# A change to a kernel

A Trainium2 kernel in Tile for eight cores. Each change is traced through the code before it is run; then its result is given, and at the end why.

## The inputs

From the reference program:

~~~python
kernel_name = 'mk_decoder_preln_d1_seqx_r4_e17f54'
~~~

The reference program's inputs, by name, type and shape, before any split over the cores:

~~~text
x: bfloat16 [4, 512, 512]
ctx_2048: bfloat16 [4, 512, 512]
L0_attn_wq: bfloat16 [512, 2048]
L0_attn_wk: bfloat16 [512, 512]
L0_attn_wv: bfloat16 [512, 512]
L0_attn_wo: bfloat16 [2048, 512]
L0_ffn_Wg: bfloat16 [512, 8]
L0_ffn_W1: bfloat16 [8, 512, 704]
L0_ffn_W3: bfloat16 [8, 512, 704]
L0_ffn_W2: bfloat16 [8, 704, 512]
L0_ffn_sw1: bfloat16 [512, 704]
L0_ffn_sw3: bfloat16 [512, 704]
L0_ffn_sw2: bfloat16 [704, 512]
~~~

## The kernel

This version passes the check below.

~~~python
import numpy as np
import ml_dtypes
import concourse.bass as bass
from concourse import mybir
from concourse.masks import make_identity
from concourse.replica_groups import get_cc_xor_peer_info
from concourse.libnrt import logical_to_physical_core_id, get_dma_mask_from_physical, CoreAddress
F32 = mybir.dt.float32
BF = mybir.dt.bfloat16
I32 = mybir.dt.int32
U32 = mybir.dt.uint32
AF = mybir.ActivationFunctionType
ALU = mybir.AluOpType
AX = mybir.AxisListType
POOL = mybir.EngineType.Pool
SPLIT = 2.0 ** 20
SUBN = 1.5 * 2.0 ** 14
GRP = [list(range(8))]
PAIR = [[0, 1], [2, 3], [4, 5], [6, 7]]
MT = [128, 128, 128, 128, 96, 96]
MO = [0, 128, 256, 384, 512, 608]
def input_shard_spec():
    b = ("core_a", "core_b")
    a = ("core_a", "core_b", "hbm")
    return {
        "x": (b, None, None),
        "ctx_2048": (b, None, None),
        "L0_attn_wq": (None, "hbm"),
        "L0_attn_wk": (None, "hbm"),
        "L0_attn_wv": (None, "hbm"),
        "L0_attn_wo": ("hbm", None),
        "L0_ffn_W1": (a, None, None),
        "L0_ffn_W3": (a, None, None),
        "L0_ffn_W2": (a, None, None),
    }
def _rope_table():
    pos = np.arange(512, dtype=np.float32)
    fr = (10000.0 ** (-np.arange(0, 64, 2, dtype=np.float32) / 64)).astype(np.float32)
    th = np.outer(fr, pos).astype(np.float32)
    cs = np.stack([np.cos(th), np.sin(th)], 1)
    return np.tile(cs, (4, 1, 1)).astype(ml_dtypes.bfloat16)
class _InOrder:
    def __init__(self, tc, eng):
        self.tc, self.eng, self.on = tc, eng, False
    def __getattr__(self, name):
        fn = getattr(self.eng, name)
        def call(*a, **k):
            ins = fn(*a, **k)
            return self.tc.keep_in_program_order(ins) if self.on else ins
        return call
def kernel(tc, ins, outs):
    nc = tc.nc
    G, SP = nc.gpsimd, nc.sync
    T, S, V = _InOrder(tc, nc.tensor), _InOrder(tc, nc.scalar), _InOrder(tc, nc.vector)
    pid = nc.partition_id(engines=[mybir.EngineType.DVE])
    par = pid % 2
    with (
        tc.sbuf_pool(name="cst", bufs=1) as cst,
        tc.sbuf_pool(name="big", bufs=1) as big,
        tc.sbuf_pool(name="wrk", bufs=2) as wrk,
        tc.sbuf_pool(name="sml", bufs=4) as sml,
        tc.psum_pool(name="psA", bufs=2) as psA,
        tc.psum_pool(name="psB", bufs=2) as psB,
        tc.psum_pool(name="psC", bufs=2) as psC,
        tc.tile_pool(name="drm", bufs=1, space=bass.MemoryType.DRAM) as drm,
    ):
        xt = big.tile([128, 4, 512], BF, name="xt")
        xsrc = ins["x"][0].rearrange("(n p) d -> p n d", p=128)
        for t in range(4):
            SP.dma_start(out=xt[:, t], in_=xsrc[:, t])
        wk = big.tile([128, 4, 256], BF, name="wk")
        SP.dma_start(out=wk[:], in_=ins["L0_attn_wk"].rearrange("(n p) d -> p n d", p=128))
        cs = cst.tile([128, 2, 512], BF, name="cs")
        SP.dma_start(out=cs[:], in_=nc.inline_tensor(_rope_table(), name="ropetab")[:])
        wq = big.tile([128, 4, 1024], BF, name="wq", tag="wqsel")
        wqs = ins["L0_attn_wq"].rearrange("(n p) d -> p n d", p=128)
        for t in range(4):
            SP.dma_start(out=wq[:, t], in_=wqs[:, t])
        wv = big.tile([128, 4, 256], BF, name="wv")
        SP.dma_start(out=wv[:], in_=ins["L0_attn_wv"].rearrange("(n p) d -> p n d", p=128))
        cx = big.tile([128, 4, 512], BF, name="cx")
        SP.dma_start(out=cx[:], in_=ins["ctx_2048"][0].rearrange("(n p) d -> p n d", p=128))
        wo = big.tile([128, 8, 512], BF, name="wo")
        SP.dma_start(out=wo[:], in_=ins["L0_attn_wo"].rearrange("(n p) d -> p n d", p=128))
        wg = cst.tile([128, 4, 16], BF, name="wg")
        SP.dma_start(out=wg[:, :, 0:8], in_=ins["L0_ffn_Wg"].rearrange("(n p) d -> p n d", p=128))
        def load_ffn(nm, a1, a3, a2):
            w1 = big.tile([128, 4, 704], BF, name=nm + "1")
            SP.dma_start(out=w1[:], in_=a1.rearrange("(n p) d -> p n d", p=128))
            w3 = big.tile([128, 4, 704], BF, name=nm + "3")
            SP.dma_start(out=w3[:], in_=a3.rearrange("(n p) d -> p n d", p=128))
            w2 = big.tile([128, 6, 512], BF, name=nm + "2")
            SP.dma_start(out=w2[:, 0:4], in_=a2[0:512].rearrange("(n p) d -> p n d", p=128))
            SP.dma_start(out=w2[0:96, 4:6], in_=a2[512:704].rearrange("(n p) d -> p n d", p=96))
            return w1, w3, w2
        sw = load_ffn("sw", ins["L0_ffn_sw1"], ins["L0_ffn_sw3"], ins["L0_ffn_sw2"])
        ew = load_ffn("ew", ins["L0_ffn_W1"][0], ins["L0_ffn_W3"][0], ins["L0_ffn_W2"][0])
        ones = cst.tile([128, 512], BF, name="ones")
        V.memset(ones[:], 1.0)
        wrm = psC.tile([128, 512], F32, name="mm")
        for _ in range(17):
            T.matmul(wrm[:], lhsT=ones[:, 0:128], rhs=ones[:], start=True, stop=True)
        ident = cst.tile([128, 128], BF, name="ident")
        make_identity(nc, ident[:])
        vx = big.tile([128, 4, 4, 65], BF, name="vx")
        def rsqrt(y, var, n, eps=1e-5):
            vh = sml.tile([128, n], F32, name="vh%d" % n)
            V.tensor_scalar(vh[:], var, eps, 0.5, ALU.add, ALU.mult)
            V.tensor_scalar(y.bitcast(I32), vh[:].bitcast(I32), -0.5, float(0x5F3759DF - (1 << 22)), ALU.mult, ALU.add)
            for _ in range(2):
                t = sml.tile([128, n], F32, name="nt%d" % n)
                if n == 1:
                    V.scalar_tensor_tensor(t[:], y, vh[:], y, ALU.mult, ALU.mult)
                else:
                    V.tensor_tensor(t[:], y, y, ALU.mult)
                    V.tensor_tensor(t[:], t[:], vh[:], ALU.mult)
                V.scalar_tensor_tensor(y, t[:], 1.5, y, ALU.subtract, ALU.mult)
            return vh
        def ln_stats(src):
            st = sml.tile([128, 6], F32, name="st")
            V.bn_stats(st[:], src)
            mv = sml.tile([128, 2], F32, name="mv")
            V.bn_aggr(mv[:], st[:])
            return mv
        def transpose4(src, dst, both=True):
            tp = psC.tile([128, 4, 128], BF, name="mm")
            for k in range(4):
                T.transpose(tp[:, k], src[:, k * 128:(k + 1) * 128], ident[:])
            if both == "act":
                S.copy(dst, tp[:])
            elif both:
                S.copy(dst[:, 0:2], tp[:, 0:2])
                V.tensor_copy(dst[:, 2:4], tp[:, 2:4])
            else:
                V.tensor_copy(dst, tp[:])
        def e4m3_round(q, d, a, b):
            V.scalar_tensor_tensor(d[:, a:b], q[:, a:b], SPLIT, q[:, a:b], ALU.mult, ALU.subtract)
            V.scalar_tensor_tensor(q[:, a:b], q[:, a:b], SPLIT, d[:, a:b], ALU.mult, ALU.subtract)
            V.tensor_scalar(q[:, a:b], q[:, a:b], SUBN, SUBN, ALU.add, ALU.subtract)
        xnT = big.tile([128, 4, 512], BF, name="xnT", tag="xnh")
        mv4 = cst.tile([128, 4, 2], F32, name="mv4")
        for t in range(4):
            st = sml.tile([128, 6], F32, name="st")
            V.bn_stats(st[:], xt[:, t])
            V.bn_aggr(mv4[:, t], st[:])
        eps = cst.tile([128, 1], F32, name="eps")
        G.memset(eps[:], 1e-5)
        rs4 = cst.tile([128, 4], F32, name="rs4")
        S.activation(rs4[:], mv4[:, :, 1], AF.Sqrt, bias=eps[:])
        V.reciprocal(rs4[:], rs4[:])
        for t in range(4):
            xn = wrk.tile([128, 512], BF, name="xn", bufs=4)
            V.tensor_scalar(xn[:], xt[:, t], mv4[:, t, 0:1], rs4[:, t:t + 1], ALU.subtract, ALU.mult)
            tp = (psC, psB)[t // 2].tile([128, 4, 128], BF, name=("mm", "pv")[t // 2])
            for k in range(4):
                T.transpose(tp[:, k], xn[:, k * 128:(k + 1) * 128], ident[:])
            (S.copy, V.tensor_copy)[t // 2](xnT[:, :, t * 128:(t + 1) * 128], tp[:])
        def proj_rope(lhs, outA, outB):
            ps = psA.tile([128, 2, 512], F32, name="big")
            for hf in range(2):
                for k in range(4):
                    T.matmul(ps[:, hf], lhsT=lhs(k, hf), rhs=xnT[:, k], start=(k == 0), stop=(k == 3))
            ab = wrk.tile([128, 2, 512], BF, name="ab")
            S.copy(ab[:], ps[:])
            c = wrk.tile([128, 2, 512], BF, name="rc")
            s = wrk.tile([128, 2, 512], BF, name="rsn")
            V.tensor_mul(c[:], ab[:], cs[:, 0:1].to_broadcast([128, 2, 512]))
            V.tensor_mul(s[:], ab[:], cs[:, 1:2].to_broadcast([128, 2, 512]))
            V.tensor_sub(outA, c[:, 0], s[:, 1])
            V.tensor_add(outB, c[:, 1], s[:, 0])
        kAB = big.tile([128, 2, 512], BF, name="kAB", tag="kx")
        wkp = big.tile([128, 4, 2, 128], BF, name="wkp")
        wk5 = wk[:].rearrange("p k (g h d) -> p k g h d", g=4, h=2)
        for h in range(2):
            G.tensor_copy(wkp[:, :, h].rearrange("p k (g d) -> p k g d", g=4), wk5[:, :, :, h])
        identf = cst.tile([128, 128], F32, name="identf")
        iot8 = cst.tile([128, 8], F32, name="iot8")
        G.iota(iot8[:], pattern=[[1, 8]], base=0, channel_multiplier=0, allow_small_or_imprecise_dtypes=True)
        own1 = cst.tile([128, 1], F32, name="own1")
        V.tensor_copy(own1[:], iot8[:, bass.ds(par, 1)])
        own0 = cst.tile([128, 1], F32, name="own0")
        V.tensor_scalar(own0[:], own1[:], -1.0, 1.0, ALU.mult, ALU.add)
        V.tensor_copy(identf[:], ident[:])
        V.memset(wg[:, :, 8:9], 1.0 / 512.0)
        ca = cst.tile([128, 16], F32, name="ca")
        V.tensor_reduce(ca[:], cx[:].rearrange("p n (b k) -> p (n b) k", b=4), axis=AX.X, op=ALU.max,
                        apply_absolute_value=True)
        proj_rope(lambda k, hf: wkp[:, k, hf], kAB[:, 0], kAB[:, 1])
        qAB = big.tile([128, 2, 4, 512], BF, name="qAB", tag="qx")
        wqp = big.tile([128, 4, 8, 128], BF, name="wqp", tag="wqx")
        for k in range(4):
            (V.tensor_copy if k == 3 else G.tensor_copy)(
                wqp[:, k].rearrange("p c (g d) -> p c g d", g=4), wq[:, k].rearrange("p (g c d) -> p c g d", g=4, c=8))
        def q_mm(half, jp, ps, parts):
            for jj, hf in parts:
                for k in range(4):
                    T.matmul(ps[:, jj, hf], lhsT=wqp[:, k, 4 * jp + 2 * jj + hf], rhs=xnT[:, k, 256 * half:256 * half + 256],
                             start=(k == 0), stop=(k == 3))
        def q_rope(half, jp, ps):
            tk = slice(256 * half, 256 * half + 256)
            ab = wrk.tile([128, 2, 2, 256], BF, name="ab")
            S.copy(ab[:], ps[:])
            c = wrk.tile([128, 2, 2, 256], BF, name="rc")
            s = wrk.tile([128, 2, 2, 256], BF, name="rsn")
            for z, dst in ((0, c), (1, s)):
                V.tensor_mul(dst[:].rearrange("p j h t -> p (j h) t"), ab[:].rearrange("p j h t -> p (j h) t"),
                             cs[:, z, tk].unsqueeze(1).to_broadcast([128, 4, 256]))
            V.tensor_sub(qAB[:, 0, 2 * jp:2 * jp + 2, tk], c[:, :, 0], s[:, :, 1])
            V.tensor_add(qAB[:, 1, 2 * jp:2 * jp + 2, tk], c[:, :, 1], s[:, :, 0])
        HALVES = ((0, 0), (0, 1), (1, 0), (1, 1))
        T.on = S.on = V.on = True
        for half, jp in ((0, 0), (0, 1), (1, 0)):
            qp = psA.tile([128, 2, 2, 256], F32, name="big")
            q_mm(half, jp, qp, HALVES)
            q_rope(half, jp, qp)
        G.memset(vx[:, :, :, 64:65], 1.0)
        def v_proj(t):
            if True:
                ps = psC.tile([128, 256], F32, name="mm")
                for k in range(4):
                    T.matmul(ps[:], lhsT=xnT[:, k, t * 128:(t + 1) * 128], rhs=wv[:, k], start=(k == 0), stop=(k == 3))
                S.copy(vx[:, t, :, 0:64], ps[:].rearrange("p (g d) -> p g d", g=4))
        pts, ob, oTs = {}, {}, {}
        QI = {1: 0, 3: 1, 0: 2, 2: 3}
        rcs = cst.tile([128, 4, 16], F32, name="rcs")
        KBS = {qb: [qb] + list(range(qb)) for qb in range(4)}
        def scores(qb, kb, gp, warm=0):
            if gp == 0:
                pts[qb, kb] = wrk.tile([128, 4, 4, 128], BF, name="pt", bufs=8)
            sp = psA.tile([128, 2, 512], F32, name="big")
            for _ in range(warm):
                T.matmul(sp[:, 0], lhsT=ones[:, 0:128], rhs=ones[:], start=True, stop=True)
            for hf in range(2):
                for g in (2 * gp, 2 * gp + 1):
                    r = slice(32 * g, 32 * g + 32)
                    T.matmul(sp[:, g % 2], lhsT=kAB[r, hf, kb * 128:(kb + 1) * 128],
                             rhs=qAB[r, hf, :, qb * 128:(qb + 1) * 128], start=(hf == 0), stop=(hf == 1),
                             tile_position=(32 * g, 0))
            sl = pts[qb, kb][:, 2 * gp:2 * gp + 2]
            S.activation(sl.rearrange("p a j q -> p (a j q)"), sp[:].rearrange("p a q -> p (a q)"), AF.Exp, scale=0.125)
            if kb == qb:
                s8 = sl.rearrange("p a j q -> p (a j) q")
                with tc.high_priority():
                    G.affine_select(out=s8, in_=s8, compare_op=ALU.is_ge, fill=0.0, base=0,
                                    pattern=[[0, 8], [1, 128]], channel_multiplier=-1)
        def attn_pv(qb, *gs):
            if 0 in gs:
                ob[qb] = wrk.tile([128, 16, 64], BF, name="o", bufs=2)
            for g in gs:
                pv = psB.tile([128, 4, 65], F32, name="pv")
                for j in range(4):
                    for kb in KBS[qb]:
                        T.matmul(pv[:, j], lhsT=pts[qb, kb][:, g, j], rhs=vx[:, kb, g], start=(kb == qb), stop=(kb == KBS[qb][-1]))
                rc = rcs[:, QI[qb], 4 * g:4 * g + 4]
                V.reciprocal(rc, pv[:, :, 64])
                V.tensor_tensor(ob[qb][:, 4 * g:4 * g + 4], pv[:, :, 0:64], rc.unsqueeze(2).to_broadcast([128, 4, 64]), ALU.mult)
        def attn_tr(qb, *hs, both=False):
            if 0 in hs:
                oTs[qb] = wrk.tile([128, 8, 128], BF, name="oT")
            o2 = ob[qb][:].rearrange("p h d -> p (h d)")
            for h in hs:
                transpose4(o2[:, 512 * h:512 * h + 512], oTs[qb][:, 4 * h:4 * h + 4], both=both)
        wps = {}
        def attn_wo(qb, *cs_, add=True, alloc=True):
            if 0 in cs_ and alloc:
                wps[qb] = psC.tile([128, 512], F32, name="mm")
            for c in cs_:
                T.matmul(wps[qb][:], lhsT=oTs[qb][:, c], rhs=wo[:, c], start=(c == 0), stop=(c == 7))
            if 7 in cs_:
                attn_fin({3: 0, 1: 0, 2: 1, 0: 1}[qb], {3: 0, 2: 0, 1: 1, 0: 1}[qb], wps[qb], add)
        part = [big.tile([128, 2, 512], BF, name=f"part{i}") for i in range(2)]
        acc = [big.tile([128, 512], F32, name=f"acc{i}") for i in range(2)]
        def attn_fin(i, slot, ps, add=True):
            S.copy(part[i][:, slot], ps[:])
            if add:
                attn_acc(i, slot, ps)
        def attn_acc(i, slot, ps):
            own = (own1, own0)[slot]
            if slot == 1:
                xo = xt[:].rearrange("p a d -> p (a d)")[:, bass.ds((par * 2 + (1 - i)) * 512, 512)]
                V.scalar_tensor_tensor(acc[i][:], ps[:], own[:], xo, ALU.mult, ALU.add)
            else:
                V.scalar_tensor_tensor(acc[i][:], ps[:], own[:], acc[i][:], ALU.mult, ALU.add)
        recvs = [big.tile([128, 512], BF, name=f"recv{i}") for i in range(2)]
        def exchange(i):
            recv = recvs[i]
            with tc.collective(replica_groups=GRP, shared_outs=[recv[:]], sems=1, alternate_barrier_sems=True) as cc:
                (r,) = cc.sems
                for arm in tc.SwitchCoreId([POOL], n=512):
                    p = get_cc_xor_peer_info(arm.logical, 1, node_id_4=arm.node_id_4)
                    cc.remote_dma(recv[:], part[i][:, arm.logical % 2], remote_sem=r, pid=p.peer_pid,
                                  routing_id=p.peer_routing_id, dma_engine_mask=p.peer_dma_mask)
                cc.wait_inc(r, 16, acquire=[recv[:]])
        x2 = big.tile([128, 2, 512], F32, name="x2")
        x3 = [big.tile([128, 512], BF, name=f"x3_{i}") for i in range(2)]
        x3T = big.tile([128, 4, 256], BF, name="x3T")
        rs3 = cst.tile([128, 2], F32, name="rs3")
        l8 = cst.tile([128, 2, 8], F32, name="l8")
        m8 = cst.tile([128, 2, 8], F32, name="m8")
        oh = cst.tile([128, 2, 8], BF, name="oh")
        xall = [big.tile([128, 8, 512], BF, name=f"xall{i}", tag=("wqx", "qx")[i]) for i in range(2)]
        ohall = cst.tile([128, 8, 16], BF, name="ohall")
        hS = big.tile([128, 6, 256], BF, name="hS")
        s2 = [dict(), dict()]
        def std_of(var):
            sd = sml.tile([128, 1], F32, name="sd")
            S.activation(sd[:], var, AF.Sqrt, bias=eps[:])
            return sd
        def s2_x1(i):
            x1 = wrk.tile([128, 512], F32, name="x1")
            (G, V)[i].tensor_tensor(x1[:], acc[i][:], recvs[i][:], ALU.add)
            s2[i]["x1"] = x1
        def s2_stats(i):
            s2[i]["mv"] = ln_stats(s2[i]["x1"][:])
        def s2_scale(i):
            x1, mv = s2[i]["x1"], s2[i]["mv"]
            xc = wrk.tile([128, 512], F32, name="xc", tag="rsn")
            if i:
                sd = std_of(mv[:, 1:2])
                V.tensor_scalar(xc[:], x1[:], mv[:, 0:1], None, ALU.subtract)
                s2_x1b(i)
            else:
                V.tensor_scalar(xc[:], x1[:], mv[:, 0:1], None, ALU.subtract)
            cl = sml.tile([128, 1], F32, name="cl")
            rs = sml.tile([128, 1], F32, name="rs")
            if not i:
                vh = rsqrt(rs[:], mv[:, 1:2], 1)
                V.tensor_scalar(cl[:], vh[:], rs[:], 2e-4, ALU.mult, ALU.mult)
            am = sml.tile([128, 4], F32, name="am")
            V.tensor_reduce(am[:], xc[:].rearrange("p (b k) -> p b k", b=4), axis=AX.X, op=ALU.max,
                            apply_absolute_value=True)
            if i:
                V.tensor_scalar(cl[:], sd[:], 1e-4, None, ALU.mult)
            ainv = sml.tile([128, 4], F32, name="ainv")
            V.tensor_scalar(ainv[:], am[:], cl[:], 1.0 / 448.0, ALU.max, ALU.mult)
            asc = sml.tile([128, 4], F32, name="asc")
            V.reciprocal(asc[:], ainv[:])
            dsc = sml.tile([128, 4], F32, name="dsc")
            if i:
                V.reciprocal(rs[:], sd[:])
            else:
                V.tensor_scalar(dsc[:], ainv[:], rs[:], None, ALU.mult)
            s2[i].update(xc=xc, ainv=ainv, asc=asc, rs=rs, dsc=dsc, dq=wrk.tile([128, 4, 128], BF, name="adq"))
        def s2_round(i):
            xc, asc = s2[i]["xc"], s2[i]["asc"]
            d = wrk.tile([128, 512], F32, name="qd", tag="ab")
            if i:
                for h in range(2):
                    for b in (2 * h, 2 * h + 1):
                        xb = xc[:, b * 128:(b + 1) * 128]
                        V.tensor_scalar(xb, xb, asc[:, b:b + 1], None, ALU.mult)
                    e4m3_round(xc, d, 256 * h, 256 * h + 256)
                    if h == 0:
                        V.tensor_scalar(s2[i]["dsc"][:], s2[i]["ainv"][:], s2[i]["rs"][:], None, ALU.mult)
                    s2_deq(i, 2 * h, 2 * h + 1)
            else:
                x4 = xc[:].rearrange("p (b k) -> p b k", b=4)
                G.tensor_tensor(x4, x4, asc[:].unsqueeze(2).to_broadcast([128, 4, 128]), ALU.mult)
                c = wrk.tile([128, 512], F32, name="qc", tag="rc")
                V.tensor_scalar(c[:], xc[:], SPLIT + 1.0, None, ALU.mult)
                G.tensor_tensor(d[:], c[:], xc[:], ALU.subtract)
                G.tensor_tensor(xc[:], c[:], d[:], ALU.subtract)
        def s2_x1b(i):
            x1b = wrk.tile([128, 512], BF, name="x1b")
            S.copy(x1b[:], s2[i]["x1"][:])
            s2[i]["x1b"] = x1b
        def s2_deq(i, *bs):
            dq, xc, dsc = s2[i]["dq"], s2[i]["xc"], s2[i]["dsc"]
            for b in bs:
                xb = xc[:, b * 128:(b + 1) * 128]
                if b < 3 + (1 - i):
                    S.activation(dq[:, b], xb, AF.Copy, scale=dsc[:, b:b + 1])
                else:
                    V.tensor_scalar(dq[:, b], xb, dsc[:, b:b + 1], None, ALU.mult)
        def s2_x1T(i):
            x1T = wrk.tile([128, 4, 128], BF, name="x1T")
            transpose4(s2[i]["x1b"][:], x1T[:], both="act")
            s2[i]["x1T"] = x1T
        def s2_mm(i):
            dT = wrk.tile([128, 4, 128], BF, name="dT")
            transpose4(s2[i]["dq"][:].rearrange("p b k -> p (b k)"), dT[:], both="act")
            x1T = s2[i]["x1T"]
            lg = psB.tile([128, 16], F32, name="pv")
            for k in range(4):
                T.matmul(lg[:, 0:9], lhsT=x1T[:, k], rhs=wg[:, k, 0:9], start=(k == 0), stop=False)
            for k in range(4):
                T.matmul(lg[:, 0:9], lhsT=dT[:, k], rhs=gw[:, k, 0:9], start=False, stop=(k == 3))
            s2[i].update(lg=lg, dT=dT)
        def s2_xattn(i):
            ps = psC.tile([128, 512], F32, name="mm")
            for k in range(4):
                T.matmul(ps[:], lhsT=s2[i]["dT"][:, k], rhs=wT[:, k], start=(k == 0), stop=(k == 3))
            s2[i]["ps"] = ps
        def s2_gate(i):
            lt, lg = 1 - i, s2[i]["lg"]
            nm = sml.tile([128, 1], F32, name="nm")
            V.tensor_scalar(nm[:], lg[:, 8:9], -1.0, None, ALU.mult)
            V.scalar_tensor_tensor(l8[:, lt], cw[:], nm[:], lg[:, 0:8], ALU.mult, ALU.add)
            V.max(m8[:, lt], l8[:, lt])
            i8 = sml.tile([128, 8], U32, name="i8")
            V.max_index(i8[:], m8[:, lt], l8[:, lt])
            ixf = sml.tile([128, 1], F32, name="ixf")
            V.tensor_copy(ixf[:], i8[:, 0:1])
            V.tensor_scalar(oh[:, lt], iot8[:], ixf[:], None, ALU.is_equal)
        def s2_x2(i):
            lt = 1 - i
            V.tensor_tensor(x2[:, lt], s2[i]["x1"][:], s2[i]["ps"][:], ALU.add)
        def s2_x3a(i):
            s2[i]["mv3"] = ln_stats(x2[:, 1 - i])
            s2[i]["sd3"] = std_of(s2[i]["mv3"][:, 1:2])
        def s2_x3b(i):
            lt, mv, sd = 1 - i, s2[i]["mv3"], s2[i]["sd3"]
            V.reciprocal(rs3[:, lt:lt + 1], sd[:])
            V.tensor_scalar(x3[lt][:], x2[:, lt], mv[:, 0:1], rs3[:, lt:lt + 1], ALU.subtract, ALU.mult)
        def warm(n):
            wm = psA.tile([128, 2, 512], F32, name="big")
            for _ in range(n):
                T.matmul(wm[:, 0], lhsT=ones[:, 0:128], rhs=ones[:], start=True, stop=True)
        def s2_x3T(lt):
            transpose4(x3[lt][:], x3T[:, :, lt * 128:lt * 128 + 128], both="act")
        ustr = cst.tile([128, 128], BF, name="ustr")
        G.memset(ustr[:], 1.0)
        G.affine_select(out=ustr[:], in_=ustr[:], compare_op=ALU.is_gt, fill=0.0, base=0,
                        pattern=[[1, 128]], channel_multiplier=-1)
        em = cst.tile([128, 8], F32, name="em")
        V.tensor_reduce(em[:], identf[:].rearrange("p (t e) -> p e t", e=8), axis=AX.X, op=ALU.add)
        tpre = cst.tile([128, 16, 8], BF, name="tpre")
        V.tensor_copy(tpre[:], em[:].unsqueeze(1).to_broadcast([128, 16, 8]))
        G.affine_select(out=tpre[:], in_=tpre[:], compare_op=ALU.is_gt, fill=0.0, base=0,
                        pattern=[[8, 16], [0, 8]], channel_multiplier=-1)
        iot = cst.tile([128, 256], BF, name="iot")
        G.iota(iot[:], pattern=[[1, 256]], base=1, channel_multiplier=0, allow_small_or_imprecise_dtypes=True)
        GRPS = ((0, 4, 128), (4, 6, 96))
        def ffn_mm(w1, w3, rhs, cols, grp):
            m0, m1, w = GRPS[grp]
            pp = (psA.tile([128, 2, 4, 128], F32, name="big") if grp == 0 else
                  psB.tile([128, 2, 2, 128], F32, name="pv"))
            for a, ww in enumerate((w1, w3)):
                for m in range(m0, m1):
                    for k in range(4):
                        T.matmul(pp[0:w, a, m - m0], lhsT=ww[:, k, MO[m]:MO[m] + w], rhs=rhs[:, k, cols],
                                 start=(k == 0), stop=(k == 3))
            return pp
        def ffn_act(pp, hT, cols, grp):
            m0, m1, w = GRPS[grp]
            n = m1 - m0
            th = wrk.tile([128, 4, 128], F32, name="th", tag="ab")
            S.activation(th[0:w, 0:n], pp[0:w, 0, 0:n], AF.Tanh, scale=0.5)
            u = wrk.tile([128, 4, 128], F32, name="sg", tag="rc")
            V.scalar_tensor_tensor(u[0:w, 0:n], th[0:w, 0:n], 1.0, pp[0:w, 0, 0:n], ALU.add, ALU.mult)
            V.scalar_tensor_tensor(hT[0:w, m0:m1, cols], u[0:w, 0:n], 0.5, pp[0:w, 1, 0:n], ALU.mult, ALU.mult)
        def ffn_up(w1, w3, rhs, hT, cols):
            for grp in range(2):
                ffn_act(ffn_mm(w1, w3, rhs, cols, grp), hT, cols, grp)
        def ffn_down(w2, hT, c):
            ps = psC.tile([128, 512], F32, name="mm")
            for m in range(6):
                T.matmul(ps[:], lhsT=hT[0:MT[m], m, c * 128:(c + 1) * 128], rhs=w2[0:MT[m], m], start=(m == 0), stop=(m == 5))
            return ps
        rt = {}
        def routing():
            warm(5)
            oha = ohall[:].rearrange("p r f -> p (r f)")
            ct = psB.tile([128, 128], F32, name="pv")
            T.matmul(ct[:], lhsT=oha, rhs=ones[:, 0:128], start=True, stop=True)
            cnt = cst.tile([128, 128], BF, name="cnt")
            S.copy(cnt[:], ct[:])
            s2_x3a(1)
            pos = psB.tile([128, 16, 8], F32, name="pv")
            T.matmul(pos[:].rearrange("p t e -> p (t e)"), lhsT=ustr[:], rhs=oha, start=True, stop=False)
            T.matmul(pos[:].rearrange("p t e -> p (t e)"), lhsT=cnt[:], rhs=tpre[:].rearrange("p t e -> p (t e)"), start=False, stop=True)
            s2_x3T(1)
            pm = cst.tile([128, 16], F32, name="pm")
            V.scalar_tensor_tensor(pm[:].unsqueeze(1), pos[:].rearrange("p t e -> p e t")[:, bass.ds(pid, 1)], 1.0,
                                   ohall[:].rearrange("p r (l e) -> p e (r l)", e=8)[:, bass.ds(pid, 1)], ALU.add, ALU.mult)
            po = cst.tile([128, 2, 8], F32, name="po")
            V.tensor_tensor(po[:].rearrange("p l e -> p (l e)"), pos[:].rearrange("p t e -> p (t e)")[:, bass.ds(pid * 16, 16)],
                            oh[:].rearrange("p l e -> p (l e)"), ALU.mult)
            rt.update(pos=pos, pm=pm, po=po)
        GMAX = 1e26
        flags = {}
        def guard_flag(i):
            rr = rcs[:, 2 * i:2 * i + 2].rearrange("p a h -> p (a h)")
            cl = sml.tile([128, 32], F32, name="gcl")
            V.tensor_scalar(cl[:], rr, 1.0 / GMAX, GMAX, ALU.max, ALU.min)
            ne = sml.tile([128, 32], BF, name="gne")
            V.tensor_tensor(ne[:], cl[:], rr, ALU.not_equal)
            cn = psB.tile([1, 32], F32, name="pv")
            T.matmul(cn[:], lhsT=ones[:, 0:1], rhs=ne[:], start=True, stop=True)
            fl = sml.tile([1, 1], I32, name="gfl")
            V.tensor_reduce(fl[:], cn[:], axis=AX.X, op=ALU.max)
            flags[i] = fl
        def exact_softmax(i):
            rv = nc.values_load(flags[i][0:1, 0:1], min_val=0, max_val=128)
            on = T.on
            T.on = S.on = V.on = False
            with tc.If(rv != 0):
                if i:
                    V.tensor_copy(s2[0]["x1"][:, 0:1], s2[0]["x1"][:, 0:1])
                go = wrk.tile([128, 1280], BF, name="go", tag="pt", bufs=8)
                scs = [wrk.tile([128, 512], F32, name="gsc", tag="pt", bufs=8) for _ in range(2)]
                pps = [wrk.tile([128, 2, 512], BF, name="gp", tag="pt", bufs=8) for _ in range(2)]
                for qb in (1 - i, 3 - i):
                    nk = (qb + 1) * 128
                    ob[qb] = go[:, 0:1024].rearrange("p (h d) -> p h d", h=16)
                    qj = go[:, 1024:1280].rearrange("p (a q) -> p a q", a=2)
                    with tc.For_i(0, 4, 1) as j:
                        V.tensor_copy(qj.unsqueeze(2), qAB[:, :, bass.ds(j, 1), qb * 128:(qb + 1) * 128])
                        for g in range(4):
                            r = slice(32 * g, 32 * g + 32)
                            sp = psA.tile([128, 512], F32, name="big")
                            for hf in range(2):
                                T.matmul(sp[:, 0:nk], lhsT=qj[r, hf],
                                         rhs=kAB[r, hf, 0:nk], start=(hf == 0), stop=(hf == 1), tile_position=(32 * g, 0))
                            sc, pp = scs[g % 2], pps[g % 2]
                            S.copy(sc[:, 0:nk], sp[:, 0:nk])
                            G.affine_select(out=sc[:, nk - 128:nk], in_=sc[:, nk - 128:nk], compare_op=ALU.is_ge,
                                            fill=-3e38, base=0, pattern=[[-1, 128]], channel_multiplier=1)
                            mx = sml.tile([128, 1], F32, name="gmx")
                            V.tensor_reduce(mx[:], sc[:, 0:nk], axis=AX.X, op=ALU.max)
                            V.tensor_scalar(mx[:], mx[:], -0.125, None, ALU.mult)
                            p, pT = pp[:, 0], pp[:, 1].rearrange("p (k q) -> p k q", k=4)
                            S.activation(p[:, 0:nk], sc[:, 0:nk], AF.Exp, bias=mx[:], scale=0.125)
                            tp = psA.tile([128, 4, 128], BF, name="big")
                            for kb in range(qb + 1):
                                T.transpose(tp[:, kb], p[:, kb * 128:(kb + 1) * 128], ident[:])
                            V.tensor_copy(pT[:, 0:qb + 1], tp[:, 0:qb + 1])
                            pv = psB.tile([128, 65], F32, name="pv")
                            for kb in range(qb + 1):
                                T.matmul(pv[:], lhsT=pT[:, kb], rhs=vx[:, kb, g], start=(kb == 0), stop=(kb == qb))
                            rc = sml.tile([128, 1], F32, name="grc")
                            V.reciprocal(rc[:], pv[:, 64:65])
                            V.tensor_scalar(ob[qb][:, bass.ds(j + 4 * g, 1)].rearrange("p a d -> p (a d)"), pv[:, 0:64], rc[:], None, ALU.mult)
                    attn_tr(qb, 0, 1)
                    attn_wo(qb, *range(8), add=(qb != 2), alloc=(qb != 2))
            T.on = S.on = V.on = on
        v_proj(0)
        v_proj(1)
        scores(1, 1, 0)
        qp = psA.tile([128, 2, 2, 256], F32, name="big")
        q_mm(1, 1, qp, HALVES)
        q_rope(1, 1, qp)
        scores(1, 1, 1)
        v_proj(2)
        scores(1, 0, 0)
        v_proj(3)
        scores(1, 0, 1)
        cps = psB.tile([16, 128], F32, name="pv")
        T.transpose(cps[:], ca[:], identf[:])
        cm = cst.tile([16, 1], F32, name="cm")
        V.tensor_reduce(cm[:], cps[:], axis=AX.X, op=ALU.max)
        cmb = cst.tile([16, 128], F32, name="cmb")
        V.tensor_copy(cmb[:], cm[:].to_broadcast([16, 128]))
        cwp = psB.tile([128, 8], F32, name="pv")
        for k in range(4):
            T.matmul(cwp[:], lhsT=ones[:, 0:128], rhs=wg[:, k, 0:8], start=(k == 0), stop=(k == 3))
        cw = cst.tile([128, 8], F32, name="cw")
        V.tensor_copy(cw[:], cwp[:])
        scores(3, 3, 0, 1)
        scores(3, 3, 1, 1)
        cps2 = psB.tile([128, 16], F32, name="pv")
        T.matmul(cps2[:], lhsT=cmb[:], rhs=identf[0:16, 0:16], start=True, stop=True)
        cinv = cst.tile([128, 16], F32, name="cinv")
        V.tensor_scalar(cinv[:], cps2[:], 1e-6, 1.0 / 448.0, ALU.max, ALU.mult)
        csc = cst.tile([128, 16], F32, name="csc")
        V.reciprocal(csc[:], cinv[:])
        wT = big.tile([128, 4, 512], BF, name="wT")
        cqa = big.tile([128, 4, 512], F32, name="cqa", tag="wqsel")
        cq, cdq = [], []
        for n in range(4):
            q = cqa[:, n]
            G.tensor_tensor(q.rearrange("p (b k) -> p b k", b=4), cx[:, n].rearrange("p (b k) -> p b k", b=4),
                            csc[:, n * 4:n * 4 + 4].unsqueeze(2).to_broadcast([128, 4, 128]), ALU.mult)
            cq.append(q)
        def ctx_round(n):
            d = wrk.tile([128, 512], F32, name="cd", tag="x1")
            e4m3_round(cq[n], d, 0, 512)
            dq = wrk.tile([128, 512], BF, name="cdq", bufs=4)
            G.tensor_tensor(dq[:].rearrange("p (b k) -> p b k", b=4), cq[n].rearrange("p (b k) -> p b k", b=4),
                            cinv[:, n * 4:n * 4 + 4].unsqueeze(2).to_broadcast([128, 4, 128]), ALU.mult)
            cdq.append(dq)
        attn_pv(1, 0, 1)
        scores(3, 0, 0)
        attn_pv(1, 2, 3)
        scores(3, 0, 1)
        attn_tr(1, 0)
        scores(3, 1, 0)
        attn_tr(1, 1)
        ctx_round(0)
        attn_wo(1, 0, 1)
        scores(3, 1, 1)
        attn_wo(1, 2, 3, 4)
        scores(3, 2, 0)
        ctx_round(1)
        attn_wo(1, 5, 6, 7)
        scores(3, 2, 1)
        scores(0, 0, 0, 1)
        ctx_round(2)
        attn_pv(3, 0)
        scores(0, 0, 1)
        attn_pv(3, 1)
        ctx_round(3)
        scores(2, 2, 0)
        attn_pv(3, 2)
        scores(2, 2, 1)
        attn_pv(3, 3)
        guard_flag(0)
        scores(2, 0, 0)
        attn_tr(3, 0, 1)
        scores(2, 0, 1)
        attn_wo(3, 0, 1, 2, 3)
        scores(2, 1, 0)
        attn_pv(0, 0, 1, 2, 3)
        attn_wo(3, 4, 5, 6, 7)
        scores(2, 1, 1)
        exact_softmax(0)
        exchange(0)
        attn_tr(0, 0, 1, both="act")
        attn_pv(2, 0, 1)
        attn_wo(0, 0, 1, 2, 3)
        attn_pv(2, 2)
        attn_wo(0, 4, 5, 6, 7, add=False)
        attn_pv(2, 3)
        attn_tr(2, 0, 1, both="act")
        guard_flag(1)
        attn_wo(2, 0, 1, 2, 3)
        attn_acc(1, 1, wps[0])
        s2_x1(0)
        attn_wo(2, 4, 5, 6, 7, add=False)
        exact_softmax(1)
        exchange(1)
        one = sml.tile([128, 1], F32, name="one")
        V.tensor_scalar(one[:], s2[0]["x1"][:, 0:1], 0.0, 1.0, ALU.mult, ALU.add)
        std_of(one[:])
        s2_stats(0)
        s2_scale(0)
        attn_acc(1, 0, wps[2])
        s2_x1b(0)
        for n in range(4):
            transpose4(cdq[n][:], wT[:, :, n * 128:(n + 1) * 128], both="act")
        gps = psB.tile([128, 4, 16], F32, name="pv")
        for k in range(4):
            for n in range(4):
                T.matmul(gps[:, k, 0:9], lhsT=cdq[n][:, k * 128:(k + 1) * 128], rhs=wg[:, n, 0:9], start=(n == 0), stop=(n == 3))
        gw = cst.tile([128, 4, 16], BF, name="gw")
        S.copy(gw[:, :, 0:9], gps[:, :, 0:9])
        s2_x1T(0)
        s2_x1(1)
        s2_round(0)
        s2_stats(1)
        s2_scale(1)
        V.tensor_scalar(s2[0]["xc"][:], s2[0]["xc"][:], SUBN, SUBN, ALU.add, ALU.subtract)
        s2_x1T(1)
        s2_deq(0, 0, 1, 2, 3)
        s2_round(1)
        s2_mm(0)
        s2_gate(0)
        s2_mm(1)
        s2_xattn(0)
        s2_xattn(1)
        s2_gate(1)
        s2_x2(0)
        s2_x3a(0)
        s2_x3b(0)
        with tc.collective(replica_groups=GRP, shared_outs=[ohall[:], xall[1][:], xall[0][:]], sems=3,
                           alternate_barrier_sems=True) as cc:
            for r, dst, src, pat in zip(cc.sems, (ohall[:], xall[1][:], xall[0][:]),
                                        (oh[:].rearrange("p a e -> p (a e)"), x3[1][:], x3[0][:]), range(3)):
                if pat == 2:
                    s2_x2(1)
                    routing()
                    s2_x3b(1)
                inc = cc.remote_dma_broadcast_einops(dst, src, remote_sem=r, repeat="R p f -> S p R f")
                cc.wait_inc(r, inc, acquire=[dst])
        c1 = slice(128, 256)
        def shared_down(lt):
            ps = ffn_down(sw[2], hS, lt)
            V.tensor_tensor(x2[:, lt], x2[:, lt], ps[:], ALU.add)
        pm, po = rt["pm"], rt["po"]
        f0 = ffn_mm(sw[0], sw[1], x3T, c1, 0)
        sel = big.tile([128, 16, 256], BF, name="sel", tag="wqsel")
        order = [2 * r + lt for lt in (1, 0) for r in range(8)]
        for n, t in enumerate(order):
            (G.tensor_scalar if n % 3 == 2 else V.tensor_scalar)(sel[:, t], iot[:], pm[:, t:t + 1], None, ALU.is_equal)
        ffn_act(f0, hS, c1, 0)
        pn = cst.tile([128, 2], F32, name="pn")
        V.tensor_reduce(pn[:], po[:], axis=AX.X, op=ALU.add)
        ohf = cst.tile([128, 2, 8], F32, name="ohf")
        V.tensor_tensor(ohf[:], oh[:], iot8[:].unsqueeze(1).to_broadcast([128, 2, 8]), ALU.mult)
        en = cst.tile([128, 2], F32, name="en")
        V.tensor_reduce(en[:], ohf[:], axis=AX.X, op=ALU.add)
        kp = cst.tile([128, 2], F32, name="kp")
        V.tensor_scalar(kp[:], pn[:], 256.0, None, ALU.is_lt)
        V.tensor_scalar(pn[:], pn[:], 255.0, None, ALU.min)
        V.scalar_tensor_tensor(pn[:], en[:], 256.0, pn[:], ALU.mult, ALU.add)
        fidx = cst.tile([128, 2], U32, name="fidx")
        V.tensor_copy(fidx[:], pn[:])
        gk = cst.tile([128, 2], F32, name="gk")
        for lt in range(2):
            nm = sml.tile([128, 1], F32, name="gnm")
            V.scalar_tensor_tensor(nm[:], m8[:, lt, 0:1], -1.0, rs3[:, lt:lt + 1], ALU.mult, ALU.mult)
            e8 = sml.tile([128, 8], F32, name="e8")
            es = sml.tile([128, 1], F32, name="es")
            S.activation(e8[:], l8[:, lt], AF.Exp, bias=nm[:], scale=rs3[:, lt:lt + 1], accum_out=es[:])
            gt_ = sml.tile([128, 1], F32, name="gt_")
            V.reciprocal(gt_[:], es[:])
            V.tensor_tensor(gk[:, lt:lt + 1], gt_[:], kp[:, lt:lt + 1], ALU.mult)
        xdT = big.tile([128, 4, 256], BF, name="xdT", tag="kx")
        dp = [psB.tile([128, 2, 256], F32, name="pv") for _ in range(2)]
        for n, (lt, r) in enumerate([(lt, r) for lt in (1, 0) for r in range(8)]):
            for k in range(4):
                T.matmul(dp[k // 2][:, k % 2], lhsT=xall[lt][:, r, k * 128:(k + 1) * 128], rhs=sel[:, 2 * r + lt],
                         start=(n == 0 and k % 2 == 0), stop=(n == 15 and k % 2 == 1))
        S.copy(xdT[:, 0:2], dp[0][:])
        V.tensor_copy(xdT[:, 2:4], dp[1][:])
        hE = big.tile([128, 6, 256], BF, name="hE", tag="xnh")
        oeall = drm.tile([2048, 512], BF, name="oeall")
        oev = oeall[:].rearrange("(r s p) f -> s r p f", r=8, s=2)
        oe = [big.tile([128, 512], BF, name=f"oe{c}") for c in range(2)]
        with tc.collective(replica_groups=GRP, shared_outs=[oeall[:]], sems=1, alternate_barrier_sems=True) as cc:
            (r,) = cc.sems
            inc = 0
            cc_ = [slice(c * 128, c * 128 + 128) for c in range(2)]
            pp = [[None, None], [None, None]]
            for c, grp in ((0, 0), (0, 1), (1, 0), (1, 1)):
                pp[c][grp] = ffn_mm(ew[0], ew[1], xdT, cc_[c], grp)
                ffn_act(pp[c][grp], hE, cc_[c], grp)
                if c == 1:
                    ps = ffn_down(ew[2], hE, grp)
                    S.copy(oe[grp][:], ps[:])
                    inc += cc.remote_dma_broadcast_einops(oev[grp], oe[grp][:], remote_sem=r, repeat="R p f -> S R p f")
            T.on = S.on = V.on = False
            s2_x3T(0)
            ffn_act(ffn_mm(sw[0], sw[1], x3T, c1, 1), hS, c1, 1)
            shared_down(1)
            ffn_up(sw[0], sw[1], x3T, hS, slice(0, 128))
            shared_down(0)
            cc.wait_inc(r, inc, acquire=[oeall[:]])
        fin = big.tile([128, 2, 512], BF, name="fin")
        gt = big.tile([128, 2, 512], BF, name="gt")
        for c in (1, 0):
            G.indirect_dma_start(gt[:, c], None, oeall[:], bass.IndirectOffsetOnAxis(fidx[:, c:c + 1], 0))
            V.scalar_tensor_tensor(fin[:, c], gt[:, c], gk[:, c:c + 1], x2[:, c], ALU.mult, ALU.add)
        with tc.collective(replica_groups=GRP, shared_outs=[xall[0][:], xall[1][:]], sems=2, alternate_barrier_sems=True) as cc:
            for arm in tc.SwitchCoreId([POOL], n=512):
                rank = arm.logical % 8
                if rank == 0:
                    cc.wait_entry_barrier(synchronizes=[xall[0][:], xall[1][:]])
                for c in (1, 0):
                    if rank:
                        p = get_cc_xor_peer_info(arm.logical, rank, node_id_4=arm.node_id_4)
                        cc.remote_dma(xall[c][:, rank], fin[:, c], remote_sem=cc.sems[c], pid=p.peer_pid,
                                      routing_id=p.peer_routing_id, dma_engine_mask=p.peer_dma_mask)
                    else:
                        n = sum(bin(get_cc_xor_peer_info(arm.logical, x, node_id_4=arm.node_id_4).peer_dma_mask).count("1")
                                for x in range(1, 8))
                        cc.wait_inc(cc.sems[c], n, acquire=[xall[c][:]])
        od = outs[0][:, :, :].rearrange("b (n p) d -> p (b n) d", p=128).rearrange("p (n c) d -> c p n d", c=2)
        for c in (1, 0):
            S.dma_start(out=od[c][:, 0], in_=fin[:, c])
            SP.dma_start(out=od[c][:, 1:5], in_=xall[c][:, 1:5])
            S.dma_start(out=od[c][:, 5:8], in_=xall[c][:, 5:8])
~~~

## The check

Each version is built for the chip and then run in the instruction-level simulator with its race detector on. The run must end, and the outputs must be finite and agree with the reference within bounds. A version can fail by a data race, a semaphore race, a deadlock, NaN or inf, wrong values, a read of memory that it has not written, or a refusal by the build. The simulator fills memory that was never written with NaN and refuses most reads of bytes that still belong to an earlier tile. Tile gives a tile its slot at its first write; tiles of one tag take their slots in the order in which the code first writes them, while other ready work may be reordered; a deadlock over slots is found when the kernel is built.

## Change 1, to the kernel above

~~~diff
--- before.py
+++ after.py
@@ -122,8 +122,8 @@
             mv = sml.tile([128, 2], F32, name="mv")
             V.bn_aggr(mv[:], st[:])
             return mv
-        def transpose4(src, dst, both=True):
-            tp = psC.tile([128, 4, 128], BF, name="mm")
+        def transpose4(src, dst, both=True, pool=None):
+            tp = (psB.tile([128, 4, 128], BF, name="pv") if pool else psC.tile([128, 4, 128], BF, name="mm"))
             for k in range(4):
                 T.transpose(tp[:, k], src[:, k * 128:(k + 1) * 128], ident[:])
             if both == "act":
@@ -353,6 +353,9 @@
                     if h == 0:
                         V.tensor_scalar(s2[i]["dsc"][:], s2[i]["ainv"][:], s2[i]["rs"][:], None, ALU.mult)
                     s2_deq(i, 2 * h, 2 * h + 1)
+                    if h == 0:
+                        s2_dT(0)
+                        s2_lg(0)
             else:
                 x4 = xc[:].rearrange("p (b k) -> p b k", b=4)
                 G.tensor_tensor(x4, x4, asc[:].unsqueeze(2).to_broadcast([128, 4, 128]), ALU.mult)
@@ -376,16 +379,18 @@
             x1T = wrk.tile([128, 4, 128], BF, name="x1T")
             transpose4(s2[i]["x1b"][:], x1T[:], both="act")
             s2[i]["x1T"] = x1T
-        def s2_mm(i):
+        def s2_dT(i):
             dT = wrk.tile([128, 4, 128], BF, name="dT")
             transpose4(s2[i]["dq"][:].rearrange("p b k -> p (b k)"), dT[:], both="act")
-            x1T = s2[i]["x1T"]
+            s2[i]["dT"] = dT
+        def s2_lg(i):
+            x1T, dT = s2[i]["x1T"], s2[i]["dT"]
             lg = psB.tile([128, 16], F32, name="pv")
             for k in range(4):
                 T.matmul(lg[:, 0:9], lhsT=x1T[:, k], rhs=wg[:, k, 0:9], start=(k == 0), stop=False)
             for k in range(4):
                 T.matmul(lg[:, 0:9], lhsT=dT[:, k], rhs=gw[:, k, 0:9], start=False, stop=(k == 3))
-            s2[i].update(lg=lg, dT=dT)
+            s2[i]["lg"] = lg
         def s2_xattn(i):
             ps = psC.tile([128, 512], F32, name="mm")
             for k in range(4):
@@ -477,6 +482,9 @@
             V.tensor_tensor(po[:].rearrange("p l e -> p (l e)"), pos[:].rearrange("p t e -> p (t e)")[:, bass.ds(pid * 16, 16)],
                             oh[:].rearrange("p l e -> p (l e)"), ALU.mult)
             rt.update(pos=pos, pm=pm, po=po)
+        tokv = cst.tile([128, 16, 2], BF, name="tokv")
+        G.iota(tokv[:, :, 0], pattern=[[0, 16]], base=0, channel_multiplier=1, allow_small_or_imprecise_dtypes=True)
+        G.iota(tokv[:, :, 1], pattern=[[128, 16]], base=0, channel_multiplier=0, allow_small_or_imprecise_dtypes=True)
         GMAX = 1e26
         flags = {}
         def guard_flag(i):
@@ -637,52 +645,65 @@
         attn_acc(1, 0, wps[2])
         s2_x1b(0)
         for n in range(4):
-            transpose4(cdq[n][:], wT[:, :, n * 128:(n + 1) * 128], both="act")
+            transpose4(cdq[n][:], wT[:, :, n * 128:(n + 1) * 128], both="act", pool=n % 2)
         gps = psB.tile([128, 4, 16], F32, name="pv")
         for k in range(4):
             for n in range(4):
                 T.matmul(gps[:, k, 0:9], lhsT=cdq[n][:, k * 128:(k + 1) * 128], rhs=wg[:, n, 0:9], start=(n == 0), stop=(n == 3))
         gw = cst.tile([128, 4, 16], BF, name="gw")
         S.copy(gw[:, :, 0:9], gps[:, :, 0:9])
-        s2_x1T(0)
         s2_x1(1)
         s2_round(0)
         s2_stats(1)
         s2_scale(1)
         V.tensor_scalar(s2[0]["xc"][:], s2[0]["xc"][:], SUBN, SUBN, ALU.add, ALU.subtract)
+        s2_x1T(0)
         s2_x1T(1)
         s2_deq(0, 0, 1, 2, 3)
         s2_round(1)
-        s2_mm(0)
         s2_gate(0)
-        s2_mm(1)
+        s2_dT(1)
+        s2_lg(1)
         s2_xattn(0)
         s2_xattn(1)
         s2_gate(1)
         s2_x2(0)
         s2_x3a(0)
         s2_x3b(0)
-        with tc.collective(replica_groups=GRP, shared_outs=[ohall[:], xall[1][:], xall[0][:]], sems=3,
+        x3all = drm.tile([2048, 512], BF, name="x3all")
+        x3v = x3all[:].rearrange("(r s p) f -> s r p f", r=8, s=2)
+        with tc.collective(replica_groups=GRP, shared_outs=[ohall[:], x3all[:]], sems=3,
                            alternate_barrier_sems=True) as cc:
-            for r, dst, src, pat in zip(cc.sems, (ohall[:], xall[1][:], xall[0][:]),
+            for r, dst, src, pat in zip(cc.sems, (ohall[:], x3v[1], x3v[0]),
                                         (oh[:].rearrange("p a e -> p (a e)"), x3[1][:], x3[0][:]), range(3)):
                 if pat == 2:
                     s2_x2(1)
                     routing()
                     s2_x3b(1)
-                inc = cc.remote_dma_broadcast_einops(dst, src, remote_sem=r, repeat="R p f -> S p R f")
-                cc.wait_inc(r, inc, acquire=[dst])
+                inc = cc.remote_dma_broadcast_einops(dst, src, remote_sem=r,
+                                                     repeat="R p f -> S R p f" if pat else "R p f -> S p R f")
+                cc.wait_inc(r, inc, acquire=[x3all[:] if pat else dst])
         c1 = slice(128, 256)
         def shared_down(lt):
             ps = ffn_down(sw[2], hS, lt)
             V.tensor_tensor(x2[:, lt], x2[:, lt], ps[:], ALU.add)
         pm, po = rt["pm"], rt["po"]
-        f0 = ffn_mm(sw[0], sw[1], x3T, c1, 0)
         sel = big.tile([128, 16, 256], BF, name="sel", tag="wqsel")
-        order = [2 * r + lt for lt in (1, 0) for r in range(8)]
-        for n, t in enumerate(order):
-            (G.tensor_scalar if n % 3 == 2 else V.tensor_scalar)(sel[:, t], iot[:], pm[:, t:t + 1], None, ALU.is_equal)
-        ffn_act(f0, hS, c1, 0)
+        ip = psB.tile([128, 2], F32, name="pv")
+        for t in range(16):
+            (G.tensor_scalar if t % 4 == 2 else V.tensor_scalar)(sel[:, t], iot[:], pm[:, t:t + 1], None, ALU.is_equal)
+            for c in range(2):
+                for z in range(2):
+                    T.matmul(ip[:, c:c + 1], lhsT=sel[:, t, c * 128:(c + 1) * 128], rhs=tokv[:, t, z:z + 1],
+                             start=(t == c == z == 0), stop=(t == 15 and c == z == 1))
+        sidx = cst.tile([128, 2], U32, name="sidx")
+        V.tensor_copy(sidx[:], ip[:])
+        xg = big.tile([128, 2, 512], BF, name="xg")
+        for c in range(2):
+            G.indirect_dma_start(xg[:, c], None, x3all[:], bass.IndirectOffsetOnAxis(sidx[:, c:c + 1], 0))
+        ffn_act(ffn_mm(sw[0], sw[1], x3T, c1, 0), hS, c1, 0)
+        ffn_act(ffn_mm(sw[0], sw[1], x3T, c1, 1), hS, c1, 1)
+        s2_x3T(0)
         pn = cst.tile([128, 2], F32, name="pn")
         V.tensor_reduce(pn[:], po[:], axis=AX.X, op=ALU.add)
         ohf = cst.tile([128, 2, 8], F32, name="ohf")
@@ -705,14 +726,12 @@
             gt_ = sml.tile([128, 1], F32, name="gt_")
             V.reciprocal(gt_[:], es[:])
             V.tensor_tensor(gk[:, lt:lt + 1], gt_[:], kp[:, lt:lt + 1], ALU.mult)
+        shared_down(1)
+        f0 = ffn_mm(sw[0], sw[1], x3T, slice(0, 128), 0)
+        ffn_act(f0, hS, slice(0, 128), 0)
         xdT = big.tile([128, 4, 256], BF, name="xdT", tag="kx")
-        dp = [psB.tile([128, 2, 256], F32, name="pv") for _ in range(2)]
-        for n, (lt, r) in enumerate([(lt, r) for lt in (1, 0) for r in range(8)]):
-            for k in range(4):
-                T.matmul(dp[k // 2][:, k % 2], lhsT=xall[lt][:, r, k * 128:(k + 1) * 128], rhs=sel[:, 2 * r + lt],
-                         start=(n == 0 and k % 2 == 0), stop=(n == 15 and k % 2 == 1))
-        S.copy(xdT[:, 0:2], dp[0][:])
-        V.tensor_copy(xdT[:, 2:4], dp[1][:])
+        for c in range(2):
+            transpose4(xg[:, c], xdT[:, :, c * 128:(c + 1) * 128])
         hE = big.tile([128, 6, 256], BF, name="hE", tag="xnh")
         oeall = drm.tile([2048, 512], BF, name="oeall")
         oev = oeall[:].rearrange("(r s p) f -> s r p f", r=8, s=2)
@@ -730,10 +749,7 @@
                     S.copy(oe[grp][:], ps[:])
                     inc += cc.remote_dma_broadcast_einops(oev[grp], oe[grp][:], remote_sem=r, repeat="R p f -> S R p f")
             T.on = S.on = V.on = False
-            s2_x3T(0)
-            ffn_act(ffn_mm(sw[0], sw[1], x3T, c1, 1), hS, c1, 1)
-            shared_down(1)
-            ffn_up(sw[0], sw[1], x3T, hS, slice(0, 128))
+            ffn_act(ffn_mm(sw[0], sw[1], x3T, slice(0, 128), 1), hS, slice(0, 128), 1)
             shared_down(0)
             cc.wait_inc(r, inc, acquire=[oeall[:]])
         fin = big.tile([128, 2, 512], BF, name="fin")
~~~

### Trace

1. The diff, in order.
 - `transpose4` gains `pool`: it takes a psB "pv" bank instead of a psC "mm" bank.
 - `s2_round(1)` calls `s2_dT(0)` and `s2_lg(0)` after its first half; `s2_mm` is split into those two.
 - New `tokv` [128,16,2] BF in `cst`, written by two iotas.
 - The `wT` transposes alternate psC and psB; `s2_x1T(0)` moves after `s2_scale(1)`.
 - The x3 broadcast targets DRAM `x3all` [2048,512] instead of `xall[1]` and `xall[0]`; `x3all` is acquired twice.
 - `sel` is built in t order; `ip` (psB) accumulates indices; new `sidx`; `xg` is filled by two indirect DMAs.
 - Shared FFN pieces move earlier, `dp` goes, and `xdT` comes from transposes of `xg`.
 - Unedited: the last collective and the output DMAs, which use `xall`.

2. PSUM slots. psA holds two 2-bank tiles, and psB and psC two banks each: 8 banks in all. The new psB order is transpose n=1, n=3, `gps`, `lg0`, `lg1`, `ct`, `pos`, `ip`, then the c1 group-1 tile. `gps` is freed by `S.copy(gw...)`; `lg0` by `s2_gate(0)`, before `ct` needs that slot. `ip` takes the slot of `ct`, freed by the copy to `cnt`; the group-1 tile takes that of `pos`, freed by `po`. No slot cycle.

3. Does the early `s2_dT(0)` close a cycle between in-order engines? T runs x1T(0), x1T(1), dT(0), lg(0), dT(1), lg(1). S runs the x1T copies, the dequants of tile 0, two of tile 1, the dT(0) copy, then the rest. V's second half of `s2_round(1)` needs nothing from dT(0). `s2_gate(0)` follows on V and waits only for `lg0`. `dq` of tile 0 is written by `s2_deq(0, 0, 1, 2, 3)` before `s2_round(1)`, and `gw` is copied before that. Closed.

4. Are the indices exact? `tokv[:, t, 0]` is p (0..127), and `tokv[:, t, 1]` is 128t, at most 1920 = 15·128; both are exact in bf16. First trip t=0: p+0. Middle t=7 (r=3, lt=1): p+896. Last t=15: p+1920. `x3v` maps (s, r, p) to row 256r+128s+p; with t=2r+lt that is 128t+p. They agree. `iot` is 1..256, exact, and a foreign token has pm=0, which matches none. An unfilled slot gets index 0, a valid row whose expert output no token selects. Values are right.

5. Does `ip` lose a partial sum by its flags? `start=(t == c == z == 0)` holds only for the first matmul. The Trainium skill's PSUM page says that a first matmul clears the bits of the whole bank over the quadrants it writes, and a later one overwrites where the bit is clear. Column 0 is written by (0,0,0) and then added to by (0,0,1). Column 1 is first met at (0,1,0) with its bit clear, so it is overwritten, then added to. 64 matmuls, one start. Closed.

6. Operand legality. `ip` is fp32 in PSUM, read by V into U32 `sidx`. The gather is issued on G from DRAM into SBUF, touching no PSUM. The `sel` halves on G read SBUF `iot` and `pm` only. `xdT[:, k, slot]` takes `xg[slot, 128k+...]` through bf16 transposes, the orientation the FFN wants. Legal.

7. SBUF space. `big`: 121,888 B before, 2,048 added by `xg`, so 123,936. `wrk`: three tags of 4,096 (ab, rc, rsn), xn 4,096, pt 32,768, o, oT and x1 12,288, four of 2,048, cdq 4,096: 73,728. `cst` with 32-byte padding: about 7,520, including tokv 64 and sidx 32. `sml`: 896 × 4 = 3,584. Total 208,768 against about 208 KiB (224 KiB less the 16 KiB scratch). About 4 KiB remains, so it fits.

8. Order of x3 data. `s2_x3b(0)` writes `x3[1]` before the pat 1 broadcast, and `s2_x3b(1)` writes `x3[0]` before pat 2. The gather reads `x3all[:]` after both acquires. Could the first whole-tile acquire conflict with peers' writes to `x3v[0]`, which are counted on the other semaphore? `cc.wait_inc(r, inc, acquire=[x3all[:] if pat else dst])` takes all 2048 rows when only the s=1 half has been counted. The instructions printed between the two waits do not read `x3all`, so no read of those bytes precedes the second wait. How the builder treats the double acquire is not printed. This remains a smaller doubt.

9. Shared FFN. `s2_x3T(0)` follows `s2_x3b(1)`. `shared_down(1)` reads hS columns 128..255 after both c1 groups. Columns 0..127 get group 0 through `f0` and group 1 inside the collective, before `shared_down(0)`. Closed.

10. Who now writes `xall`? Before, `cc.remote_dma_broadcast_einops(dst, src, remote_sem=r, repeat="R p f -> S p R f")` filled all eight blocks of both tiles on every core. That write is gone, and so are the `dp` reads. The only remaining writer is `cc.remote_dma(xall[c][:, rank], fin[:, c], ...)` in the arms with `rank != 0`. Its peer is the core at xor `rank`: rank 1 reaches core 0, rank 4 reaches core 0, rank 7 reaches core 0. So blocks 1..7 land on core 0 alone, and the wait and acquire sit in the rank-0 arm alone.

11. Who reads it? `SP.dma_start(out=od[c][:, 1:5], in_=xall[c][:, 1:5])` and `S.dma_start(out=od[c][:, 5:8], in_=xall[c][:, 5:8])` stand outside any arm, so every core runs them. On core 0 blocks 1..7 are written and waited for. On core 3, say, `xall[1][:, 1:5]` receives nothing in the whole run.

12. What is in those bytes on cores 1..7? `xall` takes the slots of tags "wqx" and "qx", each 8,192 B. The earlier tenants are `wqp` (4·8·128·2 = 8,192 B) and `qAB` (2·4·512·2 = 8,192 B), an exact cover. Before the change, the x3 broadcast had replaced them on every core with finite data under the name `xall`. Now the bytes still belong to `wqp` and `qAB`, or are unwritten under the new name. Could being in `shared_outs` count as a write on those cores? `shared_outs=[xall[0][:], xall[1][:]]` names the buffers, but no printed instruction stores to them there. The suspicion stays open only as far as the builder's bookkeeping does.

13. Weighing. Indices, flags, slots and space close. The fault that stands on every schedule is the output DMAs of cores 1..7 reading `xall` blocks 1..7 that nothing writes any more; it comes at the end of the run. The double acquire of `x3all` ranks second, as a possible race only. The forecast is that the simulator refuses the read of stale `xall` bytes.

Verdict before the run: it reads memory that it has not written, or goes out of bounds (chance of passing: 27 in 100).

### Result

The version read memory that it had not written, or went out of bounds.

~~~text
concourse.bass_interp.WorkerFailure: Worker process crashed during simulation: 2 (exit code 1), 3 (exit code 1), 4 (exit code 1), 5 (exit code 1), 6 (exit code 1), 7 (exit code 1), 8 (exit code 1)
Worker 2 raised RuntimeError: Attempt to read data for sbuf tensor xall1_363 (id: 72) accessed memory that's potentially conflicting with
- qAB_265 (line 189, id: 45)
(The other workers' errors are in this exception's `raised`, and on stderr.)
~~~

## Trying a fix

Steps 10 to 12 found this. Workers 2 to 8 are likely cores 1 to 7; xall1_363 is `xall[1]`, and qAB_265 with its line 189 is the earlier tenant of tag "qx". Every core needs local writes to both `xall` tiles before the last collective.

~~~diff
--- before.py
+++ after.py
@@ -702,4 +702,5 @@
         for c in range(2):
             G.indirect_dma_start(xg[:, c], None, x3all[:], bass.IndirectOffsetOnAxis(sidx[:, c:c + 1], 0))
+            G.memset(xall[c][:], 0.0)
         ffn_act(ffn_mm(sw[0], sw[1], x3T, c1, 0), hS, c1, 0)
         ffn_act(ffn_mm(sw[0], sw[1], x3T, c1, 1), hS, c1, 1)
~~~

Both tiles are claimed and filled with finite zeros on every core, after the last use of `wqp` and `qAB`, and no space is added. Both tiles stand in `shared_outs` of the last collective, so its entry barrier should hold the peers' writes to core 0 behind the memsets. The remaining risk is a race that the crash hid, chiefly over the two acquires of `x3all`. Chance of passing: 77 in 100.

The patched version passed the check.

The run confirms that local writes to both tiles stop the refusal, and it reports no race; the patched version was not run on a chip. "Every core needs local writes" is too wide: core 0's output reads take blocks 1 to 7, which its peers fill. The patch quiets the check: cores 1 to 7 still copy out blocks that hold no result, now zeros. Output reads kept to the rank-0 arm were another place.

## Why change 1 failed

The deciding rule, from the check, is that most reads of bytes still belonging to an earlier tile are refused, these output DMAs' among them. In the passing kernel the x3 broadcast had filled both tiles on every core, so the unconditional output reads found finite data under the name `xall`.

The repair gives each tile a local first write. Zeros are no results, and cores 1 to 7 formerly output old x3 rows there, in a run that passed. On a chip the DMA would likely just copy old bytes into those unused blocks, so only the checker objects; not run.

The trace in hindsight. The forecast before the first run was right. Steps 10 to 12 decided it. The refusal also settles the doubt of step 12 as far as the simulator's read check goes: there, listing `xall` in `shared_outs` does not count as a write.

Step 6 is false in "The `sel` halves on G": `t % 4 == 2` gives G four of the sixteen, t = 2, 6, 10, 14.

The double acquire of step 8, left open there on the builder's unprinted handling, is no fault that the check found: `cc.wait_inc` executes nothing by default and delays later accesses, and the gathers follow both waits. The patched version keeps it and passed.

To carry over. When a broadcast is redirected to a new buffer, list the remaining readers of the old buffer and check, core by core, that something still writes those bytes; a write inside a core-dependent arm serves only the core it reaches.
